# A change to a kernel

A Trainium2 kernel in raw Bass. Each change is traced through the code before it is run; then its result is given, and at the end why.

## The inputs

From the reference program:

~~~python
kernel_name = 'mk_hybrid_d1_jaxref_r4_16d077'
~~~

The reference program's inputs, by name, type and shape:

~~~text
L0_attn_a_x: float32 [16, 512, 512]
L0_attn_a_Wq: float32 [512, 512]
L0_attn_a_Wk: float32 [512, 512]
L0_attn_a_Wv: float32 [512, 512]
L0_attn_a_Wbeta: float32 [16, 512]
L0_attn_a_Wg1: float32 [32, 512]
L0_attn_a_Wg2: float32 [512, 32]
L0_attn_a_g_norm: float32 [512]
L0_attn_a_Wo: float32 [512, 512]
L0_attn_b_Wq: float32 [512, 512]
L0_attn_b_Wk: float32 [128, 512]
L0_attn_b_Wv: float32 [128, 512]
L0_attn_b_memory: float32 [128, 128]
L0_attn_b_memory_norm: float32 [128, 1]
L0_attn_b_memory_weight: float32 [1]
L0_ffn_W: float32 [512, 512]
L0_ffn_b: float32 [512]
L0_ffn_lora_A: float32 [8, 16, 512]
L0_ffn_lora_B: float32 [8, 512, 16]
L0_ffn_gate_w: float32 [8, 512]
L0_ffn_gate_b: float32 [8]
~~~

## The kernel

This version passes the check below. Parts that the changes do not touch are left out, as marked.

~~~python
from contextlib import ExitStack
import concourse.bass as bass
from concourse import mybir
F32 = mybir.dt.float32
F32R = mybir.dt.float32r
ALU = mybir.AluOpType
ACT = mybir.ActivationFunctionType
AX = mybir.AxisListType
P = 128
KT = 4
D = P * KT
H = 16
HD = D // H
HPT = P // HD
SPAN = 256
TS = SPAN // P
C = 64
NB = 32
LN_EPS = 1e-5
EPS = 1e-6
def split3(pe, out, a_hi, a_lo, b_hi, b_lo, first, last):
    pe.matmul(out, a_hi, b_hi, start=first, stop=False)
    pe.matmul(out, a_hi, b_lo, start=False, stop=False)
    return pe.matmul(out, a_lo, b_hi, start=False, stop=last)
def delta_rule_layer(nc, dims, x_in, w_main, w_gb, w_g2, g_norm, ident_in, masks_in, ones_in, out):
    NBATCH, SEQ = dims
    SPB = SEQ // SPAN
    tri_dram = nc.dram_tensor("tri_dram", [TS * 4, H, NB, NB], F32, kind="Internal").ap()
    beta_dram = nc.dram_tensor("beta_dram", [TS * 4, H, NB], F32, kind="Internal").ap()
    inv_dram = nc.dram_tensor("inv_dram", [TS * 4, H, NB, NB], F32, kind="Internal").ap()
    with ExitStack() as ctx:
        def sb(name, shape, dt=F32):
            return ctx.enter_context(nc.sbuf_tensor(name, shape, dt))
        def sem(name):
            return ctx.enter_context(nc.semaphore(name))
        bank = [ctx.enter_context(nc.psum_tensor(f"span_bank{n}", [P, 512], F32)) for n in range(8)]
        BA, BB, BC, BD = bank[0], bank[1], bank[2], bank[3]
        NW = 4
        w_hi = sb("w_hi", [P, NW, KT, D], F32R)
# ... lines 40 to 46 stand in the diff
        head_ones = sb("head_ones", [P, P])
        eps_t = sb("eps_t", [P, 1])
        minus_half = sb("minus_half", [P, TS])
        ln_eps = sb("ln_eps", [P, TS])
        x_sp = sb("x_sp", [P, TS, D])
        x_res = sb("x_res", [P, TS, D])
# ... lines 53 to 56 left out
        x_hi = sb("x_hi", [P, KT, SPAN], F32R)
        x_lo = sb("x_lo", [P, KT, SPAN], F32R)
        sq = sb("sq", [P, KT, SPAN])
        r_norm = sb("r_norm", [P, KT, SPAN])
# ... lines 61 to 73 stand in the diff
        uw = sb("uw", [P, TS, H, 2 * HD])
        gt = sb("gt", [P, 2, TS, KT, HD])
        state = sb("state", [P, SPB * 4 + 1, KT * HD])
        o_hi = sb("o_hi", [P, KT, SPAN], F32R)
        o_lo = sb("o_lo", [P, KT, SPAN], F32R)
        og_both = sb("og_both", [P, 2, KT, SPAN])
        og, og_sq = og_both[:, 0, :, :], og_both[:, 1, :, :]
        rhs2 = og_both[:, :, :, :].rearrange("p c g i -> p (c g i)").rearrange("p (t h e) -> p t h e", t=TS, h=H)
        w_in = sem("w_in"); w_split = sem("w_split"); c_in = sem("c_in"); pool_consts = sem("pool_consts"); dve_consts = sem("dve_consts")
# ... lines 83 to 89 stand in the diff
        gate_proj = sem("gate_proj"); gate_ready = sem("gate_ready")
        ktok = sem("ktok"); rhs_k_ready = sem("rhs_k_ready")
        kk_ready = sem("kk_ready"); tri_ready = sem("tri_ready")
        tri_out = sem("tri_out"); lane_in = sem("lane_in"); inv_ready = sem("inv_ready")
        inv_out = sem("inv_out"); inv_in = sem("inv_in")
        u0_mm = sem("u0_mm"); u0_ready = sem("u0_ready"); p_mm = sem("p_mm"); rhs2_ready = sem("rhs2_ready")
        u1_mm = sem("u1_mm"); uw_ready = sem("uw_ready")
        mw_mm = sem("mw_mm"); qeff_ready = sem("qeff_ready"); gt_mm = sem("gt_mm"); gt_ready = sem("gt_ready")
        chain_mm = sem("chain_mm"); state_ready = sem("state_ready")
        o_mm = sem("o_mm"); og_ready = sem("og_ready"); sq2_ready = sem("sq2_ready"); ms_ready = sem("ms_ready")
        ro_ready = sem("ro_ready"); ogn_ready = sem("ogn_ready"); ohi_ready = sem("ohi_ready"); olo_ready = sem("olo_ready")
        wo_mm = sem("wo_mm"); x2_ready = sem("x2_ready"); x2_stored = sem("x2_stored")
        dve_own = sem("dve_own"); ln_ready = sem("ln_ready"); ln2_ready = sem("ln2_ready"); pool_own = sem("pool_own")
        x_rows = x_in.rearrange("b (s t p) d -> b s p t d", p=P, t=TS)
        out_rows = out.rearrange("b (s t p) d -> b s p t d", p=P, t=TS)
        def at(b, s, per, k):
            return b * (SPB * per) + (s * per + k)
# ... lines 107 to 120 left out
        def _(sp):
            sp.sem_inc(x2_ready, CREDIT)
            sp.sem_inc(x2_stored, STORE_CREDIT)
            for n in range(NW):
                if n:
                    sp.wait_ge(w_split, 2 * n)
# ... lines 127 to 133 stand in the diff
            sp.dma_start(gnorm_half[:, :], g_norm).then_inc(c_in, 16)
# ... lines 135 to 141 stand in the diff
                        i0 = NB * (pb % 2)
                        sp.dma_start(tri_dram[t * 4 + pb].rearrange("h j i -> j h i"),
                                     tri[NB * pb:NB * pb + NB, s, t, :, :, i0:i0 + NB].rearrange("j g e i -> j (g e) i")
                                     ).then_inc(tri_out, 16)
                sp.wait_ge(beta_out, at(b, s, 16, 16))
                sp.dma_start(lane_b[:, :], beta_dram.rearrange("u h i -> (u h) i")).then_inc(lane_in, 16)
                sp.wait_ge(tri_out, at(b, s, 16 * TS * 4, 16 * TS * 4))
                sp.dma_start(lane_t[:, :, :], tri_dram.rearrange("u h j i -> (u h) j i")).then_inc(lane_in, 16)
            def from_lanes(b, s):
                sp.wait_ge(inv_ready, at(b, s, 1, 1))
                sp.dma_start(inv_dram.rearrange("u h j i -> (u h) j i"), lane_t[:, :, :]).then_inc(inv_out, 16)
                sp.wait_ge(inv_out, at(b, s, 16, 16))
                for t in range(TS):
                    for pb in range(4):
                        sp.dma_start(inv_b[NB * pb:NB * pb + NB, t, :, :],
# ... lines 157 to 163 left out
            def begin(first, second, third):
                to_lanes(*first)
                from_lanes(*first)
                to_lanes(*second)
# ... lines 168 to 180 left out
        def _(pool):
# ... lines 182 to 186 left out
            pool.wait_ge(c_in, 80)
# ... lines 188 to 192 left out
            def output_lo(b, s):
                for t in range(TS):
                    cols = slice(P * t, P * t + P)
                    pool.wait_ge(ohi_ready, at(b, s, TS, t + 1))
                    pool.tensor_tensor(o_lo[:, :, cols], og[:, :, cols], o_hi[:, :, cols].bitcast(F32), ALU.subtract).then_inc(olo_ready, 1)
            def begin(first, second, third):
                inverse_std(*first)
                inverse_std(*second)
# ... lines 201 to 210 left out
        def _(act):
            for n in range(NW):
                act.wait_ge(w_in, 16 * (n + 1))
# ... lines 214 to 219 stand in the diff
                act.dma_start(x_sp[:, :, :], x_rows[b % NBATCH, s]).then_inc(x_loaded, 16)
            def turned(b, s):
                for n in range(2):
                    act.wait_ge(xT_ready, at(b, s, 2, n + 1))
                    act.activation(x_hi[:, 2 * n:2 * n + 2, :], (BA, BD)[n][:, :], ACT.Copy).then_inc(xhi_ready, 1)
            def take_k(b, s, n):
                g = slice(2 * n, 2 * n + 2)
                act.wait_ge(kproj, at(b, s, 2, n + 1))
                act.activation(kq[:, g, 0, :], (BC, BD)[n][:, :].rearrange("p (g i) -> p g i", g=2), ACT.Silu).then_inc(ksilu_ready, 1)
                act.wait_ge(ksilu_ready, at(b, s, 2, n + 1))
# ... lines 230 to 239 stand in the diff
                               ACT.Silu).then_inc(q_ready, 1)
            def take_gate(b, s):
                for n in range(2):
                    act.wait_ge(gate_proj, at(b, s, 2, n + 1))
                    act.activation(gate[:, s, 2 * n:2 * n + 2, :], (BA, BB)[n][:, :], ACT.Tanh, scale=0.5).then_inc(gate_ready, 1)
            def k_inverse_norms(b, s):
# ... lines 246 to 248 left out
                for n in range(2):
                    v = r_norm[:, 2 * n:2 * n + 2, :]
                    act.wait_ge(ln_ready, at(b, s, 2, n + 1))
                    act.activation(v, v, ACT.Exp, scale=-0.5).then_inc(rk_ready, 1)
            def take_v(b, s, t):
                act.wait_ge(vproj, at(b, s, TS, t + 1))
                act.activation(rhs[:, s, t, :, 0:HD], (BA, BB)[t][:, :].rearrange("p (h e) -> p h e", h=H),
                               ACT.Copy).then_inc(v_ready, 1)
            def take_k_rows(b, s):
                for t in range(TS):
                    act.wait_ge(ktok, at(b, s, TS, t + 1))
                    act.activation(rhs[:, s, t, :, HD:2 * HD], (BD, BC)[t][:, :].rearrange("p (h e) -> p h e", h=H),
                                   ACT.Copy).then_inc(rhs_k_ready, 1)
            def take_upper(b, s, q):
                t, n = divmod(q, 2)
                act.wait_ge(u0_mm, at(b, s, 2 * TS, q + 1))
                act.activation(uw[:, t, 8 * n:8 * n + 8, :], bank[4 + q][:, :].rearrange("p (h e) -> p h e", h=8),
                               ACT.Copy).then_inc(u0_ready, 1)
            def take_lower(b, s, q):
                t, n = divmod(q, 2)
                act.wait_ge(u1_mm, at(b, s, 2 * TS, q + 1))
                act.activation(uw[:, t, 8 * n:8 * n + 8, :], bank[4 + q][:, :].rearrange("p (h e) -> p h e", h=8),
                               ACT.Copy).then_inc(uw_ready, 1)
            def take_transition(b, s):
                act.wait_ge(gt_mm, at(b, s, 1, 1))
                for half in range(2):
                    act.activation(gt[:, half, :, :, :].rearrange("p t g e -> p (t g e)"), bank[6 + half][:, 0:SPAN],
                                   ACT.Copy, scale=-1.0).then_inc(gt_ready, 1)
# ... lines 277 to 279 left out
            def output_inverse_rms(b, s):
                for n in range(2):
                    act.wait_ge(ms_ready, at(b, s, 2, n + 1))
                    act.activation(og_sq[:, 2 * n:2 * n + 2, :], bank[4 + n][:, :], ACT.Ln, bias=eps_t[:, 0:1],
                                   scale=1.0 / (4 * HD)).then_inc(ln2_ready, 1)
                for n in range(2):
                    v = og_sq[:, 2 * n:2 * n + 2, :]
                    act.wait_ge(ln2_ready, at(b, s, 2, n + 1))
                    act.activation(v, v, ACT.Exp, scale=-0.5).then_inc(ro_ready, 1)
            def output_hi(b, s):
                act.wait_ge(ogn_ready, at(b, s, KT, KT))
                for t in range(TS):
                    act.activation(o_hi[:, :, P * t:P * t + P], og[:, :, P * t:P * t + P], ACT.Copy).then_inc(ohi_ready, 1)
# ... lines 293 to 350 left out
                    take_v(*further, 1)
                    act.preload_act_table_set(SILU_SET)
            def end(now):
                pass
# ... lines 355 to 361 stand in the diff
            def features(out_ap, w, g):
                for k in range(KT):
                    last = split3(pe, out_ap, w_hi[:, w, k, P * g:P * g + P], w_lo[:, w, k, P * g:P * g + P],
                                  x_hi[:, k, :], x_lo[:, k, :], k == 0, k == KT - 1)
                return last
            def turned(b, s, first=False):
                pe.wait_ge(xn_ready, at(b, s, TS, TS))
                if not first:
                    pe.wait_ge(v_ready, at(b, s, TS, -1))
                    pe.wait_ge(rhs_k_ready, at(b, s, TS, 0))
                for n in range(2):
                    for g in range(2):
                        for t in range(TS):
                            k = 2 * n + g
                            last = pe.transpose((BA, BD)[n][:, SPAN * g + P * t:SPAN * g + P * t + P],
                                                xn[:, t, P * k:P * k + P], ident[:, :])
                    last.then_inc(xT_ready, 1)
            def project_k(b, s, n):
                if n == 0:
                    for part in range(2):
                        pe.wait_ge(xhi_ready, at(b, s, 2, part + 1))
                        pe.wait_ge(xlo_ready, at(b, s, 2, part + 1))
                        for g in range(2):
                            for k in (2 * part, 2 * part + 1):
                                for i, (w, x) in enumerate(((w_hi, x_hi), (w_hi, x_lo), (w_lo, x_hi))):
                                    last = pe.matmul(BC[:, SPAN * g:SPAN * g + SPAN], w[:, 0, k, P * g:P * g + P], x[:, k, :],
                                                     start=part == g == k == i == 0, stop=part == 1 and k == KT - 1 and i == 2,
                                                     skip_group_check=True)
                else:
                    for g in range(2):
                        last = features(BD[:, SPAN * g:SPAN * g + SPAN], 0, 2 * n + g)
                last.then_inc(kproj, 1)
            def project_gb(b, s, first=False):
                if not first:
                    pe.wait_ge(v_ready, at(b, s, TS, 0))
                for k in range(KT):
                    last = split3(pe, BB[0:HD + H, 0:SPAN], gb_hi[:, k, :], gb_lo[:, k, :],
                                  x_hi[:, k, :], x_lo[:, k, :], k == 0, k == KT - 1)
                last.then_inc(gb_proj, 1)
            def project_q(b, s, n):
                if n:
                    pe.wait_ge(ksilu_ready, at(b, s, 2, 1))
                for g in range(2):
                    last = features((BA, BC)[n][:, SPAN * g:SPAN * g + SPAN], 1, 2 * n + g)
# ... lines 406 to 413 left out
                pe.wait_ge(sq_ready, at(b, s, 2, n + 1))
                pe.matmul((BD, BC)[n][:, :], head_ones[:, :], sq[:, 2 * n:2 * n + 2, :],
                          start=True, stop=True).then_inc(ss_ready, 1)
# ... lines 417 to 423 stand in the diff
                        pe.wait_ge(x2_ready, at(*behind, TS, CREDIT + TS))
# ... lines 425 to 431 stand in the diff
                for k in range(KT):
                    last = split3(pe, (BA, BB)[t][:, :], x_hi[:, k, P * t:P * t + P], x_lo[:, k, P * t:P * t + P],
                                  w_hi[:, 2, k, :], w_lo[:, 2, k, :], k == 0, k == KT - 1)
# ... lines 435 to 441 left out
            def triangles(b, s, t):
                for e in range(HPT):
                    if t:
                        pe.wait_ge(tri_ready, at(b, s, TS * HPT, e + 1))
                    rows = slice(HD * e, HD * e + HD)
                    for g in range(KT):
                        for half in range(2):
                            i0 = P * t + C * half
                            last = pe.matmul(bank[4 + e][C * half:C * half + C, 2 * C * g:2 * C * g + 2 * C],
                                             kq[rows, g, 0, i0:i0 + C], kq[rows, g, 0:s + 2:s + 1, i0:i0 + C],
# ... lines 452 to 506 left out
            def query_corrections(b, s):
                pe.wait_ge(uw_ready, at(b, s, 2 * TS, 2 * TS))
                for t in range(TS):
                    for h in range(H):
                        g, e = h // HPT, h % HPT
                        for half in range(2):
                            rows = slice(C * half, C * half + C)
# ... lines 514 to 516 left out
            def transitions(b, s):
                for t in range(TS):
                    for h in range(H):
                        g, e = h // HPT, h % HPT
                        c0 = (t * KT + g) * HD
                        for half in range(2):
                            rows = slice(C * half, C * half + C)
# ... lines 524 to 534 left out
            def without_state(b, s):
                pe.wait_ge(gt_ready, at(b, s, 2, 2))
                for t in range(TS):
                    for h in range(H):
                        g, e = h // HPT, h % HPT
                        for half in range(2):
                            rows = slice(C * half, C * half + C)
                            pe.matmul(outer(2 * t + half, h), uw[rows, t, h, 0:HD], tri[rows, s, t, g, e, C:2 * C],
                                      start=t == 0 and g == 0, stop=False, skip_group_check=True)
            def state_inputs(b, s):
                pe.wait_ge(qeff_ready, at(b, s, 2, 2))
                for t in range(TS):
                    for h in range(H):
                        g = h // HPT
                        for half in range(2):
                            rows = slice(C * half, C * half + C)
                            pe.matmul(onward(2 * t + half, h), rhs[rows, s, t, h, HD:2 * HD], uw[rows, t, h, 0:HD],
                                      start=t == 0 and g == 0, stop=False, skip_group_check=True)
            def chain(b, s, c):
# ... lines 554 to 556 left out
                for h in range(H):
                    g, e = h // HPT, h % HPT
                    r = slice(HD * e, HD * e + HD)
                    last = pe.matmul(onward(c, h), gt[r, half, t, g, :],
                                     state[r, 4 * s + c, HD * g:HD * g + HD], start=False, stop=g == KT - 1, skip_group_check=True)
                last.then_inc(chain_mm, 1)
                for h in range(H):
                    g, e = h // HPT, h % HPT
                    r = slice(HD * e, HD * e + HD)
                    last = pe.matmul(outer(c, h), state[r, 4 * s + c, HD * g:HD * g + HD],
# ... lines 567 to 574 left out
                              start=True, stop=True).then_inc(ms_ready, 1)
            def output(b, s, t, further, ahead):
                if further:
                    if t == 0:
                        pe.wait_ge(ksilu_ready, at(*further, 2, 2))
                    else:
                        pe.wait_ge(beta_ready, at(*further, 1, 1))
                elif t == 0:
                    pe.wait_ge(x2_ready, at(b, s, TS, CREDIT))
                    if ahead:
                        pe.wait_ge(rhs_k_ready, at(*ahead, TS, TS))
                        pe.wait_ge(v_ready, at(*ahead, TS, TS))
                pe.wait_ge(ohi_ready, at(b, s, TS, t + 1))
                pe.wait_ge(olo_ready, at(b, s, TS, t + 1))
                for k in range(KT):
                    last = split3(pe, (BD, BB)[t][:, :], o_hi[:, k, P * t:P * t + P], o_lo[:, k, P * t:P * t + P],
                                  w_hi[:, 3, k, :], w_lo[:, 3, k, :], k == 0, k == KT - 1)
                last.then_inc(wo_mm, 1)
            def begin(first, second, third):
                for span in (first, second):
                    turned(*span, first=span is first)
# ... lines 596 to 598 left out
                    project_gb(*span, first=span is first)
# ... lines 600 to 607 left out
                    if span is second:
# ... lines 609 to 661 left out
        def _(dve):
            for n in range(NW):
                dve.wait_ge(w_split, 2 * n + 1)
                dve.tensor_tensor(w_lo[:, n, :, :].rearrange("p k n -> p (k n)"), stage[:, :],
                                  w_hi[:, n, :, :].rearrange("p k n -> p (k n)").bitcast(F32), ALU.subtract).then_inc(w_split, 1)
# ... lines 667 to 672 stand in the diff
            dve.wait_ge(pool_consts, 4)
            own = [0]
            def mark(ins):
# ... lines 676 to 688 left out
            def normalise(b, s, first=False):
                if not first:
# ... lines 691 to 693 left out
                for t in range(TS):
                    dve.tensor_scalar(xn[:, t, :], x_sp[:, t, :], mv[:, t, 0:1], rstd[:, t:t + 1],
                                      ALU.subtract, ALU.mult).then_inc(xn_ready, 1)
            def split_x(b, s):
                for n in range(2):
# ... lines 699 to 704 stand in the diff
                    dve.wait_ge(rk_ready, at(b, s, 2, n + 1))
                    dve.tensor_tensor(kq[:, g, 0, :], kq[:, g, 0, :], r_norm[:, g, :], ALU.mult).then_inc(k_ready, 1)
            def invert(b, s, columns):
                if columns[0] == 1:
# ... lines 709 to 711 left out
                    mark(dve.scalar_tensor_tensor(lane_t[:, :, :], lane_t[:, :, :], -1.0,
                                                  lane_b[:, :].rearrange("p (o i) -> p o i", o=1).to_broadcast([P, NB, NB]),
                                                  ALU.mult, ALU.mult))
                for m in columns:
                    n = NB - 1 - m
                    prod = lane_p[:, 0:m * n].rearrange("p (j i) -> p j i", j=m)
                    dve.wait_ge(dve_own, own[0])
                    mark(dve.tensor_tensor(prod, lane_t[:, 0:m, m:m + 1].to_broadcast([P, m, n]),
                                           lane_t[:, m:m + 1, m + 1:NB].to_broadcast([P, m, n]), ALU.mult))
                    dve.wait_ge(dve_own, own[0])
                    mark(dve.tensor_tensor(lane_t[:, 0:m, m + 1:NB], lane_t[:, 0:m, m + 1:NB], prod, ALU.add))
                if columns[-1] == NB - 2:
                    dve.wait_ge(dve_own, own[0])
                    mark(dve.tensor_tensor(lane_t[:, :, :], lane_t[:, :, :],
                                           lane_b[:, :].rearrange("p (j o) -> p j o", o=1).to_broadcast([P, NB, NB]), ALU.mult))
                    dve.wait_ge(dve_own, own[0])
                    dve.tensor_copy(lane_t[:, :, :].rearrange("p j i -> p (j i)")[:, 0:NB * NB:NB + 1],
# ... lines 729 to 736 left out
            def correct_lower(b, s, q, behind):
# ... lines 738 to 742 left out
                dve.tensor_tensor(rhs2[:, t, hs, :], rhs[:, s, t, hs, :],
                                  bank[4 + q][:, :].rearrange("p (h e) -> p h e", h=8),
                                  ALU.subtract).then_inc(rhs2_ready, 1)
# ... lines 746 to 772 left out
            def add_residual(b, s, t):
                if t == 0:
                    dve.wait_ge(res_loaded, at(b, s, 16, 16))
                dve.wait_ge(wo_mm, at(b, s, TS, t + 1))
                dve.tensor_tensor(x_res[:, t, :], x_res[:, t, :], (BD, BB)[t][:, :], ALU.add).then_inc(x2_ready, 1)
            def begin(first, second, third):
# ... lines 779 to 789 stand in the diff
                normalise(*third)
                invert(*first, range(1, NB - 1))
                clear_marks()
            COLUMNS = dict(split=range(1, 2), product=range(2, 5), under=range(5, 12), queries=range(12, 15), transitions=range(15, 23),
                           inputs=range(23, 26), chain0=range(26, 27), chain1=range(27, 28), chain2=range(28, 29),
                           values=range(29, NB - 1))
            def step(behind, now, ahead, further, beyond):
# ... lines 797 to 805 left out
                correct_lower(*now, 2, behind)
                correct_lower(*now, 3, behind)
                if further:
                    statistics(*beyond)
                invert_ahead("under")
                correct_queries(*now)
                invert_ahead("queries")
# ... lines 813 to 818 stand in the diff
                advance(*now, 0)
                invert_ahead("chain0")
                advance(*now, 1)
                invert_ahead("chain1")
# ... lines 823 to 839 left out
DH = D // (NQ * NKV)
# ... lines 841 to 847 left out
NH = NQ * NKV
SCORE_LAG = 7
# ... lines 850 to 866 left out
def token_layers(nc, dims, x2_in, w_ffn, b_ffn, lora_b, gate_b, w_q, w_kv, mem_aug_in, mem_w_in, ident_in, rank_mask_in, sel_in, head_rows_in, out):
    NBATCH, SEQ = dims
    NT = SEQ // P
    with ExitStack() as ctx:
        def sb(name, shape, dt=F32):
            return ctx.enter_context(nc.sbuf_tensor(name, shape, dt))
        def sem(name):
            return ctx.enter_context(nc.semaphore(name))
# ... lines 875 to 938 left out
        w_in = sem("row_w_in"); w_hi_done = sem("row_w_hi"); w_lo_done = sem("row_w_lo"); c_in = sem("row_c_in")
        pool_consts = sem("row_pool_consts"); mem_consts = sem("mem_consts")
        x_loaded = [sem("row_x_loaded0"), sem("row_x_loaded1")]
        x_stored = sem("row_x_stored")
        of_norm = lambda name: [sem(f"{name}_{f}") for f in ("ffn0", "attn", "ffn1")]
        of_ffn = lambda name: [sem(f"{name}_{f}") for f in ("ffn0", "ffn1")]
        var_ready = of_norm("row_var"); var_eps_ready = sem("row_var_eps"); rstd_ready = of_norm("row_rstd"); xn_ready = of_norm("row_xn")
# ... lines 946 to 950 left out
        q_mm = sem("q_mm"); qhi_ready = sem("row_qhi"); qlo_ready = sem("row_qlo"); qrelu_ready = sem("qrelu_ready"); qexpm_ready = sem("qexpm_ready"); qelu_ready = sem("qelu_ready")
        k_mm = sem("row_k_mm"); khi_ready = sem("row_khi"); klo_ready = sem("row_klo"); v_mm = sem("row_v_mm"); vT_ready = sem("vT_ready")
        vtok_mm = sem("vtok_mm"); v_ready = sem("row_v_ready")
        ksel_mm = sem("ksel_mm"); keven_ready = sem("keven_ready"); kodd_ready = sem("kodd_ready"); qsel_mm = sem("qsel_mm"); qstack_ready = sem("qstack_ready")
        mem_mm = sem("mem_mm"); amem_ready = sem("amem_ready"); amem_added = sem("amem_added")
        max_mm = sem("max_mm"); max_ready = sem("max_ready"); maxT_mm = sem("maxT_mm"); shift_ready = sem("shift_ready"); shift_in = sem("shift_in")
        score_mm = sem("score_mm"); exp_ready = sem("exp_ready"); av_mm = sem("av_mm"); av_ready = sem("av_ready")
        avT_mm = sem("avT_mm"); avn_ready = sem("avn_ready"); adot_added = sem("adot_added"); dve_own = sem("row_dve_own")
        x2_rows = x2_in.rearrange("b (t p) d -> b p t d", p=P)
        out_rows = out.rearrange("b (t p) d -> b p t d", p=P)
        def at(b, per, k):
            return b * per + k
# ... lines 963 to 1008 left out
        def _(sp):
# ... lines 1010 to 1013 left out
            for dst, src in ((mem_aug, mem_aug_in), (mem_w, mem_w_in), (bias_bc, b_ffn), (gate_b_bc, gate_b),
                             (ident2, ident_in)):
                sp.dma_start(dst[:, :], src).then_inc(c_in, 16)
            sp.dma_start(head_rows[:, :, :].rearrange("p h c -> p (h c)"), head_rows_in).then_inc(c_in, 16)
            sp.dma_start(rank_mask[:, :, :].rearrange("p e j -> p (e j)"), rank_mask_in).then_inc(c_in, 16)
# ... lines 1019 to 1043 left out
        def _(pool):
# ... lines 1045 to 1048 left out
            pool.wait_ge(c_in, 112)
# ... lines 1050 to 1093 left out
        def _(act):
            for n, (dst, size) in enumerate(((wf_hi, KT * FW), (lb_hi, D), (wq_hi, KT * D), (wkv_hi, KT * 2 * DKV), (sel, (2 * HP + 2) * P))):
                act.wait_ge(w_in, 16 * (n + 1))
                d2 = dst[:, :] if n == 1 else dst[:, :, :].rearrange("p k n -> p (k n)")
                act.activation(d2, stage[:, 0:size], ACT.Copy).then_inc(w_hi_done, 1)
            act.wait_ge(c_in, 112)
            act.activation(mem_w[:, :], mem_w[:, :], ACT.Tanh, scale=0.5).then_inc(mem_consts, 1)
            def norm_hi(b, f, t):
                act.wait_ge(xT_ready[f], at(b, NT, t + 1))
                act.activation(x_hi[:, :, P * t:P * t + P], ps[:, TURN_BANK[f][t], :].rearrange("p (k i) -> p k i", k=KT),
                               ACT.Copy).then_inc(xhi_ready[f], 1)
            def take_xa(b, f, c, t):
                act.wait_ge((left_mm, right_mm)[c][f], at(b, NT, t + 1))
                act.activation(xa[f][:, t, ER // 2 * c:ER // 2 * (c + 1)],
                               ps[:, (LEFT_BANK[f], RIGHT_BANK[f])[c][t], D // 2:D // 2 + ER // 2], ACT.Copy).then_inc(xa_ready[f], 1)
# ... lines 1109 to 1111 left out
            def take_xat(b, f):
                act.wait_ge(xaT_mm[f], at(b, 1, 1))
                act.activation(xat_hi[:, :], ps[:, XAT_BANK[f], :], ACT.Copy).then_inc(xathi_ready[f], 1)
# ... lines 1115 to 1121 left out
            def attention(b, following):
                def take_q(n):
                    act.activation(q_hi[:, n, :], ps[:, 4 + n, :], ACT.Copy).then_inc(qhi_ready, 1)
# ... lines 1125 to 1130 left out
                def q_pair(m):
                    act.wait_ge(qsel_mm, at(b, NQ * HP, m + 1))
                    act.activation(q_stack[:, m, :], ps[:, (HP + m) % STACK_BANKS, :], ACT.Copy).then_inc(qstack_ready, 1)
# ... lines 1134 to 1145 left out
                for g in range(NH + OUT_LAG):
                    for j in range(2):
                        first = 1 + 2 * g + j
# ... lines 1149 to 1152 left out
                        for m, h, tt in scores_of(g, j):
# ... lines 1154 to 1162 left out
                            act.activation(probs[:, h % PROBS, tt, :], ps[:, m % STACK_BANKS, :], ACT.Exp,
                                           scale=float(DH) ** -0.5).then_inc(exp_ready, 1)
                        quad, i = divmod(g - MAXT_LAG, 4)
                        if j == 1 and i == 0 and 0 <= quad < QUADS:
# ... lines 1167 to 1169 left out
                            act.activation(shift[:, :], ps[0:4, bank_of("maxT", quad), :], ACT.Copy, scale=-1.0).then_inc(shift_ready, 1)
# ... lines 1171 to 1174 left out
                        if (i, j) == (NT - 1, 0) and 0 <= quad < QUADS:
# ... lines 1176 to 1178 left out
                            act.activation(av_sb[:, :], ps[:, 6, :], ACT.Copy).then_inc(av_ready, 1)
                if following:
                    take_xa(following, 0, 0, NT - 1)
            def between(b, following):
# ... lines 1183 to 1201 left out
                if following is not None:
                    act.wait_ge(v_mm, at(following, 1, 1))
                    act.activation(vT, ps[:, V_BANK, :], ACT.Copy).then_inc(vT_ready, 1)
# ... lines 1205 to 1208 left out
                if following is not None:
# ... lines 1210 to 1212 left out
                    act.activation(k_hi[:, :], ps[:, K_BANK, :], ACT.Copy).then_inc(khi_ready, 1)
            in_order(begin, attention, between)
        @block.tensor
        def _(pe):
            pe.wait_ge(w_lo_done, 4)
            pe.wait_ge(w_hi_done, 5)
            pe.wait_ge(c_in, 112)
# ... lines 1220 to 1372 left out
            def attention(b, following):
# ... lines 1374 to 1397 left out
                def maximum(g, st):
# ... lines 1399 to 1404 left out
                    rows = rows_of(kv, g >= SCORE_LAG)
                    pe.matmul(ps[:, bank, :], q_stack[rows, qt, P * st:P * st + P], k_stack[rows, kv, :],
                              start=True, stop=True).then_inc(max_mm, 1)
                def score(m, h, tt):
# ... lines 1409 to 1415 left out
                    rows = rows_of(kv, h != NH - SCORE_LAG)
# ... lines 1417 to 1432 left out
                for g in range(NH + OUT_LAG):
                    for j in range(2):
                        now = scores_of(g, j)
                        first = 1 + 2 * g + j
# ... lines 1437 to 1489 left out
        def _(dve):
            for n, (lo, hi, size) in enumerate(((wf_lo, wf_hi, KT * FW), (lb_lo, lb_hi, D), (wq_lo, wq_hi, KT * D),
# ... lines 1492 to 1494 left out
                dve.tensor_tensor(flat(lo), stage[:, 0:size], flat(hi).bitcast(F32), ALU.subtract).then_inc(w_lo_done, 1)
# ... lines 1496 to 1500 left out
            dve.wait_ge(c_in, 112)
# ... lines 1502 to 1513 left out
            def normalise(b, f, t):
                dve.wait_ge(var_ready[f], at(b, NT, t + 1))
                dve.wait_ge(rstd_ready[f], at(b, NT, t + 1))
                dve.tensor_scalar(xn[f][t], xs[:, b % 2, t, :], mv[:, f, t, 0:1], rstd[:, f, t:t + 1],
                                  ALU.subtract, ALU.mult).then_inc(xn_ready[f], 1)
# ... lines 1519 to 1533 left out
            def norm_lo(b, f, t):
                dve.wait_ge(xhi_ready[f], at(b, NT, t + 1))
                dve.tensor_tensor(x_lo[:, :, P * t:P * t + P], ps[:, TURN_BANK[f][t], :].rearrange("p (k i) -> p k i", k=KT),
                                  x_hi[:, :, P * t:P * t + P].bitcast(F32), ALU.subtract).then_inc(xlo_ready[f], 1)
            def take_left(b, f, t):
# ... lines 1539 to 1543 left out
                dve.tensor_tensor(x2, x2, ps[:, LEFT_BANK[f][t], 0:D // 2], ALU.add).then_inc(left_added[f], 1)
            def take_right(b, f, t):
# ... lines 1546 to 1548 left out
                dve.tensor_tensor(x2, x2, ps[:, RIGHT_BANK[f][t], 0:D // 2], ALU.add).then_inc(right_added[f], 1)
            def gates(b, f):
# ... lines 1551 to 1558 left out
                dve.tensor_tensor(lpf, lgf, lmaxf.rearrange("p (t o) -> p t o", o=1).to_broadcast([P, NT, NE]),
                                  ALU.subtract).then_inc(ldiff_ready[f], 1)
# ... lines 1561 to 1584 left out
            def take_xat(b, f):
                dve.wait_ge(xathi_ready[f], at(b, 1, 1))
                dve.tensor_tensor(xat_lo[:, :], ps[:, XAT_BANK[f], :], xat_hi[:, :].bitcast(F32), ALU.subtract).then_inc(xatlo_ready[f], 1)
# ... lines 1588 to 1607 left out
            def attention(b, following):
                def take_q_lo(n):
                    dve.wait_ge(qhi_ready, at(b, NQ, n + 1))
                    dve.tensor_tensor(q_lo[:, n, :], ps[:, 4 + n, :], q_hi[:, n, :].bitcast(F32), ALU.subtract).then_inc(qlo_ready, 1)
# ... lines 1612 to 1676 left out
            def between(b, following):
# ... lines 1678 to 1710 left out
                if following is not None:
# ... lines 1712 to 1714 left out
                    dve.tensor_tensor(k_lo[:, :], ps[:, K_BANK, :], k_hi[:, :].bitcast(F32), ALU.subtract).then_inc(klo_ready, 1)
            in_order(begin, attention, between)
def kernel(L0_attn_a_x, L0_attn_a_Wq, L0_attn_a_Wk, L0_attn_a_Wv, L0_attn_a_Wbeta, L0_attn_a_Wg1, L0_attn_a_Wg2, L0_attn_a_g_norm,
# ... lines 1718 to 1722 left out
    def by_input(w):
        w = np.asarray(w)
        o, d = w.shape
        return np.ascontiguousarray(w.T.reshape(d // P, P, o).transpose(1, 0, 2).reshape(P, -1))
    def on_all(v):
        v = np.asarray(v).reshape(1, -1)
        return np.ascontiguousarray(np.broadcast_to(v, (P, v.shape[1])))
    j = np.arange(C)
    causal = np.concatenate([j[:, None] < j[None, :], j[:, None] <= j[None, :]], 1).astype(np.float32)
    e = np.arange(NE)
    sel = np.zeros((4, 2, DH, 2, 4, DH), np.float32)
    for kind, parts in enumerate(((0, 2), (1,), (0, 1), (2,))):
        for part in parts:
            sel[kind, :, :, :, part] = np.eye(2 * DH, dtype=np.float32).reshape(2, DH, 2, DH)
    sel = sel.reshape(4, 2 * DH, P).transpose(1, 0, 2)
    q_sel = np.zeros((NKV // 2, 2 * DH, 2, NKV // 2, P), np.float32)
    for pair in range(NKV // 2):
        q_sel[pair, :, :, pair] = sel[:, 0:2]
    sel = np.concatenate([q_sel.reshape(P, NKV * P), np.tile(sel[:, 2:4].reshape(2 * DH, 2 * P), (NKV // 2, 1))], 1)
    row = np.arange(P)
    head_rows = np.stack([np.stack([row // 64 == e, row == 64 * e + 3 * DH], 1) for e in range(2)], 1).astype(np.float32).reshape(P, 4)
    x = np.ascontiguousarray(np.asarray(L0_attn_a_x))
    w_f, lora_a, gate_w = np.asarray(L0_ffn_W), np.asarray(L0_ffn_lora_A).reshape(ER, D), np.asarray(L0_ffn_gate_w)
    arrays = {
# ... lines 1747 to 1753 stand in the diff
        "in_head_ones": np.kron(np.eye(HPT), np.ones((HD, HD))).astype(np.float32),
        "in_w_ffn": by_input(np.concatenate([w_f[:D // 2], lora_a[:ER // 2], gate_w, w_f[D // 2:], lora_a[ER // 2:]], 0)),
        "in_b_ffn": on_all(L0_ffn_b),
        "in_lora_b": np.ascontiguousarray(np.asarray(L0_ffn_lora_B).transpose(0, 2, 1).reshape(ER, D)),
        "in_gate_b": on_all(L0_ffn_gate_b),
        "in_w_q": by_input(L0_attn_b_Wq),
        "in_w_kv": by_input(np.concatenate([np.asarray(L0_attn_b_Wk), np.asarray(L0_attn_b_Wv)], 0)),
        "in_mem_aug": np.concatenate([np.asarray(L0_attn_b_memory), np.asarray(L0_attn_b_memory_norm)], 1),
# ... lines 1762 to 1764 left out
        "in_rank_mask": on_all(e[None, :] < e[:, None]).astype(np.float32),
    }
    arrays = {k: np.ascontiguousarray(v) for k, v in arrays.items()}
# ... lines 1768 to 1772 left out
    delta_rule_layer(nc, dims, a["in_x"], a["in_w_main"], a["in_w_gb"], a["in_w_g2"], a["in_g_norm"], a["in_ident"],
# ... lines 1774 to 1778 left out
~~~

## The check

Each version is built for the chip and then run in the instruction-level simulator with its race detector on. The run must end, and the outputs must be finite and agree with the reference within bounds. A version can fail by a data race, a semaphore race, a deadlock, NaN or inf, wrong values, a read of memory that it has not written, or a refusal by the build. The simulator fills memory that was never written with NaN and refuses most reads of bytes that still belong to an earlier tile. The race detector takes semaphore waits and drains, with what follows from them, as order. Queue order serves between TensorE's matmuls and transposes, except in the row-tile case below; on another engine it does not order a compute instruction's write after an earlier compute instruction's read, whatever the distance. It also counts as data races, when nothing orders them, two engines on one PSUM bank and 32-partition quadrant, reads included; two matmuls from different row tiles of one tiling mode into one bank and quadrant; and two Pool instructions in which different Q7 cores both read or both write the same 16 partitions, the cores being counted from each operand's start partition. A wait on an engine's compute instruction covers its earlier compute instructions. Most reads of SBUF or PSUM bytes last written under another tensor's name are refused, padding included.

## Change 1, to the kernel above

~~~diff
--- before.py
+++ after.py
@@ -40,7 +40,7 @@
         w_lo = sb("w_lo", [P, NW, KT, D], F32R)
         gb_hi = sb("gb_hi", [P, KT, HD + H], F32R)
         gb_lo = sb("gb_lo", [P, KT, HD + H], F32R)
-        g2 = sb("g2", [HD, D])
+        g2 = sb("g2", [3 * HD, D], F32R)
         gnorm_half = sb("gnorm_half", [P, KT])
         ident = sb("ident", [P, P])
         masks = sb("masks", [P, 2 * C])
@@ -61,13 +61,14 @@
         xn = r_norm[:, :, :].rearrange("p g i -> p (g i)").rearrange("p (t d) -> p t d", t=TS)
         kq = sb("kq", [P, KT, 1 + SPB, SPAN])
         q_eff = sb("q_eff", [P, KT, SPAN])
-        g1_beta = sb("g1_beta", [HD + H, SPAN])
-        g1, beta_t = g1_beta[0:HD, :], g1_beta[HD:HD + H, :]
+        g1 = sb("g1", [3 * HD, SPAN], F32R)
+        beta_t = sb("beta_t", [H, SPAN])
         gate = sb("gate", [P, SPB, KT, SPAN])
         rhs = sb("rhs", [P, SPB, TS, H, 2 * HD])
         tri = sb("tri", [P, SPB, TS, KT, HPT, 2 * C])
         stage = tri[:, 0, :, :, :, :].rearrange("p t g e i -> p (t g e i)")[:, 0:KT * D]
         lane_t = sb("lane_t", [P, NB, NB])
+        g2_raw = lane_t[0:3 * HD, :, :].rearrange("p j i -> p (j i)")[:, 0:D]
         lane_b = sb("lane_b", [P, NB])
         lane_p = sb("lane_p", [P, NB // 2 * (NB // 2 - 1)])
         inv_b = sb("inv_b", [P, TS, H, NB])
@@ -83,7 +84,7 @@
         x_loaded = sem("x_loaded"); var_ready = sem("var_ready"); rstd_ready = sem("rstd_ready")
         xn_ready = sem("xn_ready"); xT_ready = sem("xT_ready"); xhi_ready = sem("xhi_ready")
         xlo_ready = sem("xlo_ready"); kproj = sem("kproj"); ksilu_ready = sem("ksilu_ready")
-        gb_proj = sem("gb_proj"); g1_ready = sem("g1_ready")
+        gb_proj = sem("gb_proj"); g1_ready = sem("g1_ready"); g1_lo_ready = sem("g1_lo_ready")
         beta_ready = sem("beta_ready"); beta_out = sem("beta_out"); res_loaded = sem("res_loaded")
         qproj = sem("qproj"); q_ready = sem("q_ready"); vproj = sem("vproj"); v_ready = sem("v_ready")
         sq_ready = sem("sq_ready"); ss_ready = sem("ss_ready"); rk_ready = sem("rk_ready"); k_ready = sem("k_ready")
@@ -127,7 +128,7 @@
                 sp.dma_start(stage[:, :], w_main[n]).then_inc(w_in, 16)
             sp.wait_ge(w_split, 2 * NW)
             sp.dma_start(stage[:, 0:KT * (HD + H)], w_gb).then_inc(w_in, 16)
-            sp.dma_start(g2[:, :], w_g2).then_inc(c_in, 16)
+            sp.dma_start(g2_raw, w_g2).then_inc(c_in, 16)
             sp.dma_start(ident[:, :], ident_in).then_inc(c_in, 16)
             sp.dma_start(masks[:, :], masks_in).then_inc(c_in, 16)
             sp.dma_start(head_ones[:, :], ones_in).then_inc(c_in, 16)
@@ -135,7 +136,7 @@
             def to_lanes(b, s):
                 sp.wait_ge(beta_ready, at(b, s, 1, 1))
                 sp.dma_start(beta_dram.rearrange("u h i -> h u i"),
-                             beta_t.rearrange("h (u i) -> h u i", i=NB)).then_inc(beta_out, 16)
+                             beta_t[:, :].rearrange("h (u i) -> h u i", i=NB)).then_inc(beta_out, 16)
                 for t in range(TS):
                     sp.wait_ge(tri_ready, at(b, s, TS * HPT, HPT * (t + 1)))
                     for pb in range(4):
@@ -214,6 +215,8 @@
                 act.activation(w_hi[:, n, :, :].rearrange("p k n -> p (k n)"), stage[:, :], ACT.Copy).then_inc(w_split, 1)
             act.wait_ge(w_in, 16 * (NW + 1))
             act.activation(gb_hi[:, :, :].rearrange("p k n -> p (k n)"), stage[:, 0:KT * (HD + H)], ACT.Copy).then_inc(w_split, 1)
+            act.wait_ge(c_in, 80)
+            act.activation(g2[:, :], g2_raw, ACT.Copy).then_inc(w_split, 1)
             act.wait_ge(pool_consts, 4)
             SILU_SET, LN_EXP_SET = "silu_and_others", "natural_log_exp_and_others"
             def load_x(b, s):
@@ -230,10 +233,11 @@
                 act.activation(sq[:, g, :], kq[:, g, 0, :], ACT.Square).then_inc(sq_ready, 1)
             def take_gb(b, s, first=False):
                 act.wait_ge(gb_proj, at(b, s, 1, 1))
-                act.activation(g1, BB[0:HD, 0:SPAN], ACT.Copy).then_inc(g1_ready, 1)
+                act.activation(g1[0:HD, :], BB[0:HD, 0:SPAN], ACT.Copy).then_inc(g1_ready, 1)
+                act.activation(g1[2 * HD:3 * HD, :], BB[0:HD, 0:SPAN], ACT.Copy).then_inc(g1_ready, 1)
                 if not first:
                     act.wait_ge(beta_out, at(b, s, 16, 0))
-                act.activation(beta_t, BB[HD:HD + H, 0:SPAN], ACT.Tanh, scale=0.5).then_inc(beta_ready, 1)
+                act.activation(beta_t[:, :], BB[HD:HD + H, 0:SPAN], ACT.Tanh, scale=0.5).then_inc(beta_ready, 1)
             def take_q(b, s, n):
                 act.wait_ge(qproj, at(b, s, 2, n + 1))
                 act.activation(kq[:, 2 * n:2 * n + 2, 1 + s, :], (BA, BC)[n][:, :].rearrange("p (g i) -> p g i", g=2),
@@ -355,7 +359,7 @@
             over_spans(act, begin, step, end)
         @block.tensor
         def _(pe):
-            pe.wait_ge(w_split, 2 * (NW + 1))
+            pe.wait_ge(w_split, 2 * (NW + 2))
             pe.wait_ge(c_in, 80)
             pe.wait_ge(pool_consts, 4)
             pe.wait_ge(dve_consts, 1)
@@ -417,7 +421,8 @@
             def project_gate(b, s, n, behind=None):
                 if n == 0:
                     pe.wait_ge(q_ready, at(b, s, 2, 1))
-                    pe.wait_ge(g1_ready, at(b, s, 1, 1))
+                    pe.wait_ge(g1_ready, at(b, s, 2, 2))
+                    pe.wait_ge(g1_lo_ready, at(b, s, 1, 1))
                 else:
                     pe.wait_ge(beta_ready, at(b, s, 1, 1))
                     if behind:
@@ -425,7 +430,7 @@
                 for g in range(2):
                     f = 2 * n + g
                     last = pe.matmul((BA, BB)[n][:, SPAN * g:SPAN * g + SPAN], g2[:, P * f:P * f + P],
-                                     g1, start=True, stop=True)
+                                     g1[:, :], start=True, stop=True)
                 last.then_inc(gate_proj, 1)
             def project_v(b, s, t):
                 pe.wait_ge(gate_ready, at(b, s, 2, t + 1))
@@ -667,6 +672,9 @@
             dve.wait_ge(w_split, 2 * NW + 1)
             dve.tensor_tensor(gb_lo[:, :, :].rearrange("p k n -> p (k n)"), stage[:, 0:KT * (HD + H)],
                               gb_hi[:, :, :].rearrange("p k n -> p (k n)").bitcast(F32), ALU.subtract).then_inc(w_split, 1)
+            rows = slice(2 * HD, 3 * HD)
+            dve.wait_ge(w_split, 2 * NW + 3)
+            dve.tensor_tensor(g2[rows, :], g2_raw[rows, :], g2[rows, :].bitcast(F32), ALU.subtract).then_inc(w_split, 1)
             dve.wait_ge(c_in, 80)
             dve.tensor_scalar(gnorm_half[:, :], gnorm_half[:, :], 0.5, None, ALU.mult).then_inc(dve_consts, 1)
             dve.wait_ge(dve_consts, 1)
@@ -699,6 +707,9 @@
                     dve.wait_ge(xhi_ready, at(b, s, 2, n + 1))
                     dve.tensor_tensor(x_lo[:, 2 * n:2 * n + 2, :], (BA, BD)[n][:, :].rearrange("p (g i) -> p g i", g=2),
                                       x_hi[:, 2 * n:2 * n + 2, :].bitcast(F32), ALU.subtract).then_inc(xlo_ready, 1)
+            def split_g1(b, s):
+                dve.wait_ge(g1_ready, at(b, s, 2, 1))
+                dve.tensor_tensor(g1[HD:2 * HD, :], BB[0:HD, 0:SPAN], g1[0:HD, :].bitcast(F32), ALU.subtract).then_inc(g1_lo_ready, 1)
             def normalise_k(b, s):
                 for n in range(2):
                     g = slice(2 * n, 2 * n + 2)
@@ -779,11 +790,13 @@
                 statistics(*first)
                 normalise(*first, first=True)
                 split_x(*first)
+                split_g1(*first)
                 statistics(*second)
                 normalise_k(*first)
                 triangles(*first)
                 normalise(*second)
                 split_x(*second)
+                split_g1(*second)
                 statistics(*third)
                 normalise_k(*second)
                 triangles(*second)
@@ -813,6 +826,8 @@
                 if behind:
                     add_residual(*behind, 0)
                 invert_ahead("transitions")
+                if further:
+                    split_g1(*further)
                 if behind:
                     add_residual(*behind, 1)
                 invert_ahead("inputs")
@@ -1747,7 +1762,7 @@
         "in_x": x,
         "in_w_main": np.stack([by_input(w) for w in (L0_attn_a_Wk, L0_attn_a_Wq, L0_attn_a_Wv, L0_attn_a_Wo)]),
         "in_w_gb": by_input(np.concatenate([np.asarray(L0_attn_a_Wg1), np.asarray(L0_attn_a_Wbeta)], 0)),
-        "in_w_g2": np.ascontiguousarray(np.asarray(L0_attn_a_Wg2).T),
+        "in_w_g2": np.ascontiguousarray(np.concatenate([np.asarray(L0_attn_a_Wg2).T] * 3, 0)),
         "in_g_norm": np.ascontiguousarray(np.asarray(L0_attn_a_g_norm).reshape(KT, P).T),
         "in_ident": np.eye(P, dtype=np.float32),
         "in_masks": np.concatenate([causal, causal], 0),
~~~

### Trace

1. The hunks in order.
   - `g2` goes from `[HD, D]` fp32 to `[3 * HD, D]` F32R. HD = 512/16 = 32, so it has 96 rows.
   - `g1_beta` is split into `g1` `[96, 256]` F32R and a separate `beta_t` `[16, 256]`. `g2_raw` becomes a view of `lane_t`.
   - A new semaphore `g1_lo_ready` appears.
   - The `w_g2` DMA now lands in `g2_raw`. The `beta_t` DMA source takes `[:, :]`.
   - ScalarE gains a copy `g2_raw` to `g2`, with a `w_split` increment.
   - `take_gb` makes two copies of `BB[0:HD, 0:SPAN]`, each incrementing `g1_ready`.
   - TensorE waits for `w_split` 12. `project_gate` waits for `g1_ready` at 2 per span and for `g1_lo_ready`, and its matmul has K = 96.
   - VectorE gains the low part of `g2`, and `split_g1` called in `begin` (twice) and in `step`.
   - The host stacks Wg2 transposed three times.

2. Does the `w_split` count still hold? Four weights give 2 each, so 8. `gb_hi` makes 9, the ScalarE `g2` copy and VectorE `gb_lo` give two more (11), and the `g2` low part gives 12. VectorE's `wait_ge(w_split, 2 * NW + 1)` is 9. Only ScalarE can raise 8 to 9 and `gb_hi` is first in its FIFO, so 9 means `gb_hi`. `wait_ge(w_split, 2 * NW + 3)` is 11 and needs every increment so far, the ScalarE `g2` copy included. TensorE's `2 * (NW + 2)` is 12, the full total. The count agrees, and no wait sits on the ambiguous 10.

3. Is `g2_raw` written before it is read, and left alone until then? `sp.dma_start(g2_raw, w_g2).then_inc(c_in, 16)` is one of five c_in DMAs (g2, ident, masks, head_ones, gnorm), so 80 means all have landed. ScalarE waits for 80; VectorE reads after `w_split` 11, which follows ScalarE's wait. The view is 96 partitions by 512 of the 1024 elements in a row of `lane_t`, the same tensor name. The next printed write of `lane_t` is the load in `to_lanes`, behind `tri_out`, which is behind `tri_ready`, produced by later work that needs TensorE past `w_split` 12. Both reads are therefore earlier. Closed for the printed lines.

4. Are the `g2` operands legal? The low part has inputs `g2_raw[64:96]` and `g2[64:96]`, both SBUF and both in quadrant 2, so the two-quadrant hazard that the Trainium skill's VectorE page describes does not arise. The write to `g2[64:96]` follows ScalarE's write through the wait for 11.

5. Does the stacked product give the right sum? `g2` rows 0:32 are hi, 32:64 hi, 64:96 lo. `g1` rows 0:32 are hi (first copy), 32:64 lo (`split_g1`), 64:96 hi (second copy). The products are hi·hi, hi·lo and lo·hi, the same three as `split3`. Both operands start at partition 0 with 96 rows, and the output banks are unchanged. The values are right if the accesses are ordered.

6. Do the matmul's waits cover every row of `g1`? `pe.wait_ge(g1_ready, at(b, s, 2, 2))` is 2 for span 0, 4 for span 1, and 2(i+1) for span i: both copies. `pe.wait_ge(g1_lo_ready, at(b, s, 1, 1))` is i+1: the low rows. The n = 1 matmuls come later on the same queue. On the reverse side, the next `take_gb` waits for the next span's `gb_proj`, a TensorE increment. Whether that follows the previous gate matmuls rests on the step order, which is partly left out.

7. Is `BB` shared safely between ScalarE and VectorE in the new code? ScalarE issues, after `gb_proj`:
   - `act.activation(g1[0:HD, :], BB[0:HD, 0:SPAN], ACT.Copy).then_inc(g1_ready, 1)`
   - `act.activation(g1[2 * HD:3 * HD, :], BB[0:HD, 0:SPAN], ACT.Copy).then_inc(g1_ready, 1)`

   VectorE issues:
   - `dve.wait_ge(g1_ready, at(b, s, 2, 1))`
   - `dve.tensor_tensor(g1[HD:2 * HD, :], BB[0:HD, 0:SPAN], g1[0:HD, :].bitcast(F32), ALU.subtract)`

   For span 0 the wait value is 1, for span 1 it is 3, for span i it is 2i+1. The first copy of span i raises the count from 2i to 2i+1, so VectorE is released while the second copy is still to run. For the data this is enough, since the subtraction reads only `g1[0:32]`.

   The bank is another matter. The second copy reads `BB` partitions 0 to 31, bank 1, quadrant 0. `split_g1` reads the same partitions of the same bank. The Trainium skill's PSUM page says that any two different engines on one bank and 32-partition quadrant collide, reads against reads included, and the check counts that as a data race.

8. Does anything else order that pair? ScalarE has no wait between its two copies, and none on `g1_lo_ready`; the only printed waiter on that semaphore is TensorE. VectorE has no other wait inside `split_g1`. In `begin`, `split_g1(*first)` directly follows `split_x(*first)`, whose waits are for `xhi_ready`, earlier ScalarE work. No printed VectorE wait before it refers to the second copy or anything after it: `beta_ready`, the next ScalarE increment, is not waited for there. In the other direction, the second copy follows only `gb_proj` and the first copy. So in span 0 the two reads are unordered, and VectorE is likely to be already waiting, which makes them overlap in time too. This is a fault on the first call.

9. Does the Tanh add to it? It reads `BB[HD:HD + H]`, partitions 32 to 47, quadrant 1. Different quadrants of one bank may be accessed together, so it does not conflict with `split_g1`.

10. Can a later TensorE write hit `BB` while `split_g1` reads? `project_gate` n = 0 waits for `g1_lo_ready` before n = 1 writes `BB`, so that writer is covered. `output(..., t = 1, further)` also writes `BB`, and its printed wait is `beta_ready` of the further span, a ScalarE signal that says nothing about `split_g1`. Whether `project_gate` n = 0 stands before that call is in lines left out, so this stays open as a second possible conflict.

11. Space: `g2` keeps 2 KiB and `g1` 1 KiB per partition; `beta_t` adds 1 KiB. The growth is small and the total cannot be formed.

12. Weighing. The setup semaphores, the aliasing of `lane_t` and the arithmetic close. The pair in steps 7 and 8 does not: ScalarE's second copy and VectorE's `split_g1` read bank 1, quadrant 0 with no order between them, already in the first span. The possible conflict of step 10 would come later and depends on unseen lines. The forecast is a data race reported as a PSUM bank conflict on `BB`.

Verdict before the run: it fails with a data race (chance of passing: 5 in 100).

### Result

The version failed with a data race.

~~~text
PsumBankConflict: PSUM bank conflict (core 0): DVE READ(span_bank1) and the earlier Activation READ(span_bank1) both use PSUM bank 1, partitions 0-31, and nothing orders them: the earlier instruction is Activation instruction #16 and engine DVE is only synchronized with Activation instructions through #15.
Prior Instruction I-1392 : ACT Activation out=[dt.float32r@g1_set+16384:[[256, 32], [1, 256]]] in=[dt.float32@span_bank1_set:[[512, 32], [1, 256]], 0, 1, 0] func=ActivationFunctionType.Copy  update:S[g1_ready]++1
Current Instruction I-32023 : DVE TensorTensor wait:S[g1_ready]>=1 out=[dt.float32r@g1_set+8192:[[256, 32], [1, 256]]] in=[dt.float32@span_bank1_set:[[512, 32], [1, 256]], dt.float32@g1_set:[[256, 32], [1, 256]]] op=AluOpType.subtract  update:S[g1_lo_ready]++1
~~~

## Trying a fix

Steps 7 and 8 found it: `wait:S[g1_ready]>=1` on DVE I-32023 is `at(b, s, 2, 1)`, while ACT I-1392, Activation #16, is the second copy. Waiting for both copies orders the reads. Step 10's possible conflict in `output` gets a `g1_lo_ready` wait.

~~~diff
--- before.py
+++ after.py
@@ -584,4 +584,5 @@
                         pe.wait_ge(ksilu_ready, at(*further, 2, 2))
                     else:
+                        pe.wait_ge(g1_lo_ready, at(*further, 1, 1))
                         pe.wait_ge(beta_ready, at(*further, 1, 1))
                 elif t == 0:
@@ -709,5 +710,5 @@
                                       x_hi[:, 2 * n:2 * n + 2, :].bitcast(F32), ALU.subtract).then_inc(xlo_ready, 1)
             def split_g1(b, s):
-                dve.wait_ge(g1_ready, at(b, s, 2, 1))
+                dve.wait_ge(g1_ready, at(b, s, 2, 2))
                 dve.tensor_tensor(g1[HD:2 * HD, :], BB[0:HD, 0:SPAN], g1[0:HD, :].bitcast(F32), ALU.subtract).then_inc(g1_lo_ready, 1)
             def normalise_k(b, s):
~~~

Counts 2, 4, 6 and so on cover both ScalarE copies, so `split_g1` follows each read of bank 1, quadrant 0. The added TensorE wait keeps `output` off `BB` until the subtraction ends. It could deadlock only if VectorE needs later TensorE work before `split_g1`, and in that order the bank would be overwritten too early anyway. No space or increment changes. The left-out step order is the remaining risk. Chance of passing: 86 in 100.

The patched version passed the check.

The pass confirms that waiting for both copies orders the reads, so the patch cures the fault. It gives up the overlap of `split_g1` with ScalarE's second copy, and `output` with `t` = 1 can no longer start before `split_g1` ends. The hunk in `output`, and the forecast's claim about deadlock, rest on left-out step order. No run tested the hunk alone, so its need is not proven; the patched version was not run on a chip.

## Why change 1 failed

The deciding rule is on the Trainium skill's PSUM page and in the check: two engines with nothing to order their accesses to one bank and 32-partition quadrant can collide, reads included. Before the change `take_gb` read that quadrant once, and no printed VectorE line read what `project_gb` had put in it.

A chip would be harmed wherever the reads overlap: the page measured such a pair raising `PSUM_COLLISION` and mostly returning wrong data. This kernel on a chip: not run.

The trace in hindsight. Steps 7 and 8 decided it, and both hold. Recounted: 12 `w_split` increments, 80 for `c_in`, 2i+1 for `split_g1`, which the patched version raises to 2i+2.

Steps 6 and 10 left a point to unprinted step order, and said so. The failing run did not report step 10's second possible conflict, `output` with `t` = 1 writing `BB` beside `split_g1`. The patched version is guarded by the added `pe.wait_ge(g1_lo_ready, at(*further, 1, 1))`. Whether the omitted order already covered it stays open.

To carry over. When a change adds a second engine's access to a PSUM bank, check that every access the first engine makes to that bank and quadrant is ordered before or after it, not only the one whose result it needs. Reads against reads count.
